# A change to a kernel

A Trainium2 kernel in raw Bass. Each change is traced through the code before it is run; then its result is given, and at the end why.

## The inputs

From the reference program:

~~~python
kernel_name = 'mk_adaln_d1_jaxref_r8_0be8da'
~~~

The reference program's inputs, by name, type and shape:

~~~text
L0_attn_x: float32 [8, 512, 128]
L0_attn_pre_norm_w: float32 [128]
L0_attn_conv_w: float32 [128, 1, 4]
L0_attn_conv_b: float32 [128]
L0_attn_w_a: float32 [128, 128]
L0_attn_w_i: float32 [128, 128]
L0_attn_w_v: float32 [128, 128]
L0_attn_out_proj_w: float32 [128, 128]
L0_attn_decay_bias: float32 [128]
L0_attn_ffn_norm_w: float32 [128]
L0_attn_w_gate_up: float32 [1024, 128]
L0_attn_w_down: float32 [128, 512]
L0_ffn_gamma: float32 [128]
L0_ffn_beta: float32 [128]
L0_ffn_Wr: float32 [128, 8]
L0_ffn_br: float32 [8]
L0_ffn_W1: float32 [8, 128, 512]
L0_ffn_b1: float32 [8, 512]
L0_ffn_W2: float32 [8, 512, 128]
L0_ffn_b2: float32 [8, 128]
L0_c: float32 [8, 128]
L0_wmod: float32 [128, 768]
~~~

## The kernel

This version passes the check below. Parts that the changes do not touch are left out, as marked.

~~~python
import math
from contextlib import ExitStack
import concourse.bass as bass
from concourse import mybir
F32 = mybir.dt.float32
BF16 = mybir.dt.bfloat16
U32 = mybir.dt.uint32
I32 = mybir.dt.int32
ALU = mybir.AluOpType
ACT = mybir.ActivationFunctionType
AX_X = mybir.AxisListType.X
P = 128
CHUNK = 64
TAPS = 4
TOP = 2
WAYS = 2
RING = 8
Y_RING = 4
W1_RING, LAG = 4, 3
LN_EPS = 1e-5
RMS_EPS = 1e-6
A_MIN = 1e-10
LOG_A_MIN = math.log(A_MIN)
OM_MIN = 1e-8
GATE_MIN = 0.25
SA, CA, GA, SB, CB, GB = range(6)
RES, TMP, SCR, CONV, AA, II, OM, LL, CD, EE = range(10)
F_RES, F_TMP, F_SILU, F_XN, F_IN, F_ACT = 0, 1, 2, 4, 5, 6
F_XNT = F_ACT + 3
LN_AT = (0, 2, 2)
def layer_kernel(nc, x, cT, wmod, conv_w, conv_b, pre_w, w_aT, w_iT, w_vT, out_wT, decay_b, ffn_w, w_guT, w_dT,
                 gamma, beta, w_r, b_r, w1, b1_by_feature, w2, b2, ident, scan_mask, iota, partition_id, out):
    B, T, D = x.shape
    E, _, F = w1.shape
    NT = T // P
    TT = B * NT
    G = B // WAYS
    FC = F // P
    GC = w_guT.shape[1] // P // 2
    NC = T // CHUNK
    HALVES = 2
    HT, HB = TT // HALVES, B // HALVES
    HS = -(-((TOP * HT * P + E * (P - 1)) // P) // RING) * RING
    ST = HALVES * HS
    HQ, QN = HS // RING, ST // RING
    assert QN - HQ - 1 == HB
    mods_dram = nc.dram_tensor("mods_scratch", [B, 6 * D], F32, kind="Internal").ap()
    shift_dram = nc.dram_tensor("shift_scratch", [1, E * D], F32, kind="Internal").ap()
    xn_dram = [nc.dram_tensor(f"xn_scratch{h}", [HT * P, D], F32, kind="Internal").ap() for h in range(HALVES)]
    y_dram = [nc.dram_tensor(f"y_scratch{h}", [HS * P, D], F32, kind="Internal").ap() for h in range(HALVES)]
    with ExitStack() as ctx:
        def sb(name, shape, dt=F32):
            return ctx.enter_context(nc.sbuf_tensor(name, shape, dt))
        def sem(name):
            return ctx.enter_context(nc.semaphore(name))
        def sems(name, n):
            return [sem(f"{name}{i}") for i in range(n)]
        banks = [ctx.enter_context(nc.psum_tensor(f"bank{i}", [P, 512], F32)) for i in range(8)]
# ... lines 59 to 98 left out
        before = sb("before", [P, P], BF16)
# ... lines 100 to 113 left out
        def flat(w, a, n, rows=P):
            return work[w][0:rows, a:a + -(-n // T), :].rearrange("p a t -> p (a t)")[:, 0:n]
# ... lines 116 to 179 left out
        DOWN_BANK = (0, 4)
        hr_buf = [buf[:, TMP] for buf in mix_buf]
        def ways(g):
            return () if g is None else range(WAYS)
        def seq(g, p):
            return g * WAYS + p + 1
        def in_rounds(eng, round_of, beside_last=()):
            round_of(0, None, None)
            round_of(1, 0, None)
            with eng.Fori(2, G) as g:
                round_of(g, g - 1, g - 2)
            round_of(None, G - 1, G - 2)
            round_of(None, None, G - 1, beside_last)
        def x_of(g, p):
            return xs[:, bass.ds(g * WAYS + p, 1)].rearrange("p b n d -> p (b n) d")
        def at_place(beside, place):
            if place < len(beside) and beside[place]:
                beside[place]()
        def wait_apart(eng, settled, count, s, value):
            if not isinstance(value, int):
                value = eng.to_reg(value)
            eng.wait_ge(settled, count)
            eng.wait_ge(s, value)
        def after_first(s, n):
            return not isinstance(s, int) or s >= n
        def tiles(ap):
            return ap.rearrange("p (n d) -> p n d", d=D)
        def each_tile(row, n=NT):
            return row.unsqueeze(1).to_broadcast([P, n, row.shape[-1]])
        @block.sync
        def _(sp):
# ... lines 211 to 252 left out
            def store_y(half, q):
                for r in range(RING):
                    sp.wait_ge(y_ready, q * RING + r + 1)
                    sp.dma_start(y_dram[half][bass.ds((q * RING + r - half * HS) * P, P)],
                                 y_sb[r % Y_RING]).then_inc(y_stored[r % Y_RING], 16)
            def store_out(i, h):
                b = i * 2 + h
                sp.wait_ge(out_ready[h], i + 1)
                sp.dma_start(out[bass.ds(b, 1)].rearrange("b t d -> (b t) d").rearrange("(n p) d -> p n d", p=P),
                             tiles(mixed[h])).then_inc(out_stored[h], 16)
            with sp.Fori(0, HQ) as q:
                store_y(0, q)
            store_y(1, HQ)
            with sp.Fori(0, HB // 2) as i:
                for h in range(2):
                    store_y(1, HQ + 1 + i * 2 + h)
                    store_out(i, h)
            with sp.Fori(HB // 2, B // 2) as i:
# ... lines 271 to 275 left out
        def _(pe):
# ... lines 277 to 284 left out
            def turn(src, bank, done):
                for n in range(NT):
                    mm = pe.transpose(banks[bank][:, n * P:(n + 1) * P], src[:, n * P:(n + 1) * P], ident_sb[:])
                mm.then_inc(done, 1)
            def gate_up(g, chunks):
                for p in ways(g):
                    for c in range(GC):
                        if p * GC + c not in chunks:
                            continue
                        pe.wait_ge(hnT_copied, seq(g, p))
                        if p or c >= 2:
                            pe.wait_ge(act_ready, (g * WAYS + p) * GC + c - 1)
                        pe.matmul(banks[4 + 2 * (c % 2)][:], wgu_sb[:, c], turned[p][:],
                                  start=True, stop=True).then_inc(gate_mm, 1)
                        pe.matmul(banks[5 + 2 * (c % 2)][:], wgu_sb[:, GC + c], turned[p][:],
                                  start=True, stop=True).then_inc(up_mm, 1)
            def down(g, p):
                if g is not None:
                    pe.wait_ge(act_ready, (g * WAYS + p) * GC + GC)
                    for n in range(NT):
                        for c in range(GC):
                            mm = pe.matmul(banks[DOWN_BANK[p]][:, n * P:(n + 1) * P],
                                           ffn_buf[p][:, F_ACT + c, n * P:(n + 1) * P],
                                           wd_sb[:, c], start=(c == 0), stop=(c == GC - 1))
                    mm.then_inc(down_mm, 1)
            def turn_group(g, srcs, ready, done, copied):
                for p in ways(g):
                    pe.wait_ge(ready, seq(g, p))
                    if p:
                        pe.wait_ge(copied, seq(g, p - 1))
                    turn(srcs[p], 0, done)
            def round_of(n, a, b, beside=()):
                if b is not None:
                    pe.wait_ge(rows_loaded, 16 * 7)
# ... lines 319 to 326 left out
                gate_up(b, range(GC, GC + 2))
                at_place(beside, 0)
                if a is not None and b is not None:
                    pe.wait_ge(hrT_copied, seq(a, WAYS - 1))
                down(b, 0)
                gate_up(b, range(GC + 2, WAYS * GC))
                down(b, 1)
                at_place(beside, 1)
                for p in ways(a):
                    pe.wait_ge(rec_ready, seq(a, p))
# ... lines 337 to 364 left out
            def ranks(h):
                pe.wait_ge(counts_ready, h + 1)
                pe.wait_ge(*((tokens_ready, h) if h else (x2_ready, B)))
                counts = count_bf[:, h * HT:(h + 1) * HT].rearrange("p t e -> p (t e)")
                pe.matmul(banks[3 - h][:, 0:HT * E], before[:], counts, start=True, stop=True)
                pe.matmul(banks[3 - h][:, HT * E:2 * HT * E], ones_bf[:], counts,
                          start=True, stop=True).then_inc(ranks_mm, 1)
            def table(h):
                to = banks[2 + h][:, 0:2 * HS]
                pe.wait_ge(hot_ready, h + 1)
                pe.matmul(to, ones_bf[:], zeros_bf[:], start=True, stop=False)
                for k in range(TOP):
                    for t in range(HT):
                        pe.matmul(to, hot_slot[:, k, t], token_part[:, k, t].rearrange("p a s -> p (a s)"),
                                  start=False, stop=False)
                pe.matmul(to, ones_bf[:], zeros_bf[:], start=False, stop=True).then_inc(table_full, 1)
            def shift_products():
                pe.wait_ge(b1_relu_ready, 1)
                pe.wait_ge(expert_w_loaded, 32)
                for e in range(E):
                    half, at = divmod(e * D, 512)
                    for c in range(FC):
                        mm = pe.matmul(banks[5 + half][0:1, at:at + D], b1_relu[:, e * FC + c:e * FC + c + 1],
                                       w2_sb[:, e, c], start=(c == 0), stop=(c == FC - 1))
                mm.then_inc(shift_mm, 1)
            def first_table():
                table(0)
                shift_products()
            in_rounds(pe, round_of, (lambda: ranks(0), first_table))
            pe.wait_ge(experts_ready, 1)
            pe.wait_ge(shift_ready, 1)
            def turn_x(pair, par, r):
                s = (pair * 2 + par) * RING + r
                pe.wait_ge(x_gathered[par][r], pair * 16 + 16)
                if after_first(s, 2):
                    pe.wait_ge(xT_copied, s - 1)
                pe.transpose(banks[4 + r % 2][:, 0:P], x_slots[par][r], ident_sb[:]).then_inc(xT_mm, 1)
            def expert(s):
                return pe.value_load(expert_of[0:1, bass.ds(s, 1)], min_val=0, max_val=E - 1)
            def first(pair, par, r):
                s = (pair * 2 + par) * RING + r
                pe.wait_ge(xT_copied, s + 1)
                pe.wait_ge(w1_placed, s + 1)
                if after_first(s, 2):
                    pe.wait_ge(hT_ready, s - 1)
                for c in range(FC):
                    mm = pe.matmul(banks[r % 2][:, c * P:(c + 1) * P], w1_now[r % W1_RING][:, c * P:(c + 1) * P],
                                   xT_sb[r % 2], start=True, stop=True)
                mm.then_inc(hT_mm, 1)
            def second(pair, par, r):
                s = (pair * 2 + par) * RING + r
                e = expert(s)
                pe.wait_ge(hT_ready, s + 1)
                if after_first(s, 2):
                    pe.wait_ge(y_ready, s - 1)
                for c in range(FC):
                    mm = pe.matmul(banks[6 + r % 2][:, 0:D], hT_sb[r % 2][:, c * P:(c + 1) * P],
                                   w2_sb[:, bass.ds(e, 1), c].rearrange("p e d -> p (e d)"),
                                   start=(c == 0), stop=(c == FC - 1))
                mm.then_inc(y_mm, 1)
            def pass_of(s):
                return s // (2 * RING), s // RING % 2, s % RING
# ... lines 427 to 434 left out
            pe.wait_ge(experts_ready, 2)
            with pe.Fori(1, QN // 2) as pair:
                for s in range(2 * RING):
                    for lag, stage in enumerate(stages):
                        before_it, par, r = pass_of(s - lag)
                        stage(pair + before_it if before_it else pair, par, r)
            for s in range(ST, ST + 2):
                for lag, stage in enumerate(stages):
# ... lines 443 to 445 left out
        def _(act):
# ... lines 447 to 452 left out
            def mean_square(g, k, src, ready):
                for p in ways(g):
                    act.wait_ge(ready, seq(g, p))
                    for n in range(NT):
                        ins = nc.scalar.activation(tiles(mix_buf[p][:, (TMP, EE)[k]])[:, n], tiles(src[p])[:, n], ACT.Square,
                                                   scale=D ** -0.5, accum_out=sumsq[k * WAYS + p][:, n:n + 1])
                    ins.then_inc(rms_sum[k], 1)
            def over_rms(g, k, src, done):
                for p in ways(g):
                    act.wait_ge(rms_rstd[k], seq(g, p))
                    for n in range(NT):
                        ins = nc.scalar.activation(tiles(hr_buf[p])[:, n], tiles(src[p])[:, n], ACT.Copy,
                                                   scale=rstd[k * WAYS + p][:, n:n + 1])
                    ins.then_inc(done, 1)
            def silu(g, chunks):
                for p in ways(g):
                    for c in range(GC):
                        if p * GC + c not in chunks:
                            continue
                        act.wait_ge(gate_mm, (g * WAYS + p) * GC + c + 1)
                        if c >= 2:
                            act.wait_ge(act_ready, (g * WAYS + p) * GC + c - 1)
                        nc.scalar.activation(ffn_buf[p][:, F_SILU + c % 2], banks[4 + 2 * (c % 2)][:],
                                             ACT.Silu).then_inc(silu_ready, 1)
            h0, x2 = [h[:] for h in h_next], [buf[:, F_IN] for buf in ffn_buf]
            def round_of(n, a, b, beside=()):
                at_place(beside, 0)
                silu(b, range(2, GC))
                for p in ways(a):
# ... lines 482 to 502 left out
                for p in range(WAYS):
                    silu(b, range(GC + 2 + p, GC + 3 + p))
                    if a is not None:
# ... lines 506 to 508 left out
                        nc.scalar.activation(buf[:, CD], buf[:, CD], ACT.Exp).then_inc(decay, 1)
                at_place(beside, 1)
                mean_square(n, 0, h0, h_ready)
                over_rms(n, 0, h0, hr_ready)
# ... lines 513 to 531 left out
            def softmax_exp(h):
                at = slice(h * HT, (h + 1) * HT)
                act.wait_ge(shifted, h + 1)
                nc.scalar.activation(probs[:, at], probs[:, at], ACT.Exp).then_inc(exp_ready, 1)
            def first_softmax():
                softmax_exp(0)
            def relu_b1():
                act.wait_ge(rows_loaded, 16 * 7)
                act.wait_ge(xg_ready, B)
                nc.scalar.activation(b1_relu, b1_cols[:].rearrange("p e c -> p (e c)"),
                                     ACT.Relu).then_inc(b1_relu_ready, 1)
            in_rounds(act, round_of, (first_softmax, relu_b1))
            softmax_exp(1)
            def copy_x(q, r):
                act.wait_ge(xT_mm, q * RING + r + 1)
                nc.scalar.copy(xT_sb[r % 2], banks[4 + r % 2][:, 0:P]).then_inc(xT_copied, 1)
            def relu_h(q, r):
                s = q * RING + r
                e = act.value_load(expert_of[0:1, bass.ds(s, 1)], min_val=0, max_val=E - 1)
                act.wait_ge(hT_mm, s + 1)
                for c in range(FC):
                    at = slice(c * P, (c + 1) * P)
                    ins = nc.scalar.activation(hT_sb[r % 2][:, at], banks[r % 2][:, at], ACT.Relu,
                                               bias=b1_cols[:, bass.ds(e, 1), c])
                ins.then_inc(hT_ready, 1)
            act.wait_ge(experts_ready, 1)
            for s in range(2 * RING):
                copy_x(*divmod(s, RING))
                if s >= 1:
                    relu_h(*divmod(s - 1, RING))
            act.wait_ge(experts_ready, 2)
            with act.Fori(2, QN) as q:
                for r in range(RING):
                    copy_x(q, r)
                    relu_h(q if r >= 1 else q - 1, (r - 1) % RING)
            relu_h(QN - 1, RING - 1)
        @block.vector
        def _(dve):
# ... lines 570 to 613 left out
            def centred(g, k, src, dst, row_scale):
                for p in ways(g):
                    dve.wait_ge(ln_mv[k], seq(g, p))
                    for n in range(NT):
                        ins = nc.vector.scalar_tensor_tensor(
                            out=tiles(dst(p))[:, n], in0=src(p)[:, n], scalar=mv[LN_AT[k] * WAYS + p][:, n, 0:1],
                            in1=row_scale(p), op0=ALU.subtract, op1=ALU.mult)
                    ins.then_inc(xhat[k], 1)
            def shifted_rows(g, k, dst, row_shift):
                for p in ways(g):
                    dve.wait_ge(ln_rstd[k], seq(g, p))
                    dve.wait_ge(xhat[k], seq(g, p))
                    for n in range(NT):
                        h = tiles(dst(p))[:, n]
                        ins = nc.vector.scalar_tensor_tensor(
                            out=h, in0=h, scalar=rstd[LN_AT[k] * WAYS + p][:, n:n + 1], in1=row_shift(p),
                            op0=ALU.mult, op1=ALU.add)
                    ins.then_inc((h_ready, h2_ready, xn_ready)[k], 1)
            def row(g, p, k):
                return mods[:, bass.ds(g * WAYS + p, 1), k].rearrange("p b d -> p (b d)")
            def gated(g, chunks):
                for p in ways(g):
                    for c in range(GC):
                        if p * GC + c not in chunks:
                            continue
                        dve.wait_ge(silu_ready, (g * WAYS + p) * GC + c + 1)
                        dve.wait_ge(up_mm, (g * WAYS + p) * GC + c + 1)
                        nc.vector.tensor_tensor(ffn_buf[p][:, F_ACT + c], banks[5 + 2 * (c % 2)][:],
                                                ffn_buf[p][:, F_SILU + c % 2], ALU.mult).then_inc(act_ready, 1)
            def feed_out(g, p):
                if g is None:
                    return
                part = tiles(ffn_buf[p][:, F_RES])
                dve.wait_ge(down_mm, seq(g, p))
                dve.wait_ge(h2_free, seq(g, p))
                nc.vector.tensor_tensor(part, tiles(banks[DOWN_BANK[p]][:]),
                                        mods[:, bass.ds(g * WAYS + p, 1), GA].to_broadcast([P, NT, D]),
                                        ALU.mult).then_inc(ffn_gated, 1)
                dve.wait_ge(xg_ready, seq(g, p))
                dve.wait_ge(ffn_gated, seq(g, p))
                nc.vector.tensor_tensor(x_of(g, p), x_of(g, p), part, ALU.add).then_inc(x1_ready, 1)
            def h0(p):
                return h_next[p][:]
            def h2(p):
                return ffn_buf[p][:, F_RES]
            def xn(p):
                return ffn_buf[p][:, F_XN]
            def round_of(n, a, b, beside=()):
                gated(b, range(2))
                at_place(beside, 0)
                for k in range(TAPS):
                    for p in ways(a):
                        y, tap = mix_buf[p][:, CONV], taps[:, TAPS - 1 - k:TAPS - k]
                        h = padded[p][:, TAPS - 1 - k:TAPS - 1 - k + T]
                        if k == 0:
                            dve.wait_ge(hrT_copied, seq(a, p))
                            ins = nc.vector.tensor_scalar(y, h, tap, convb_sb[:], ALU.mult, ALU.add)
                        else:
                            dve.wait_ge(conv_step, (a * TAPS + k - 1) * WAYS + p + 1)
                            ins = nc.vector.scalar_tensor_tensor(out=y, in0=h, scalar=tap, in1=y, op0=ALU.mult,
                                                                 op1=ALU.add)
                        ins.then_inc(conv_step, 1)
                gated(b, range(2, GC))
                at_place(beside, 1)
                stats_of(n, 0, lambda p: x_of(n, p), lambda p: (x_loaded[p], n * 16 + 16))
                for p in ways(a):
                    buf = mix_buf[p]
                    dve.wait_ge(a_ready, seq(a, p))
                    nc.vector.tensor_scalar(buf[:, LL], buf[:, AA], A_MIN, None, ALU.max).then_inc(a_clip, 1)
                    dve.wait_ge(a_sq, seq(a, p))
                    nc.vector.tensor_scalar(buf[:, OM], buf[:, OM], -1.0, -OM_MIN, ALU.add,
                                            ALU.min).then_inc(one_minus, 1)
                    dve.wait_ge(i_ready, seq(a, p))
                    dve.wait_ge(lin_v, seq(a, p))
                    nc.vector.tensor_tensor(buf[:, II], buf[:, II], banks[3][:], ALU.mult).then_inc(iv_ready, 1)
                gated(b, range(GC, GC + 1))
                at_place(beside, 2)
                for p in ways(n):
                    dve.wait_ge(mods_loaded[p], n * 16 + 16)
                if a is not None:
                    dve.wait_ge(res_kept, seq(a, WAYS - 1))
                centred(n, 0, lambda p: x_of(n, p), h0, lambda p: row(n, p, CA))
                gated(b, range(GC + 1, GC + 2))
                at_place(beside, 3)
                for p in ways(a):
                    dve.wait_ge(log_a, seq(a, p))
                    nc.vector.tensor_tensor_scan(mix_buf[p][:, CD], mask_sb[:], mix_buf[p][:, LL], 0.0, ALU.mult,
                                                 ALU.add).then_inc(log_decay, 1)
                for p in ways(a):
                    dve.wait_ge(log_decay, seq(a, p))
                    nc.vector.tensor_scalar(mix_buf[p][:, EE], mix_buf[p][:, CD], LOG_A_MIN, None,
                                            ALU.max).then_inc(log_clip, 1)
                shifted_rows(n, 0, h0, lambda p: row(n, p, SA))
                feed_out(b, 0)
                gated(b, range(GC + 2, GC + 3))
                at_place(beside, 4)
                for p in ways(a):
                    dve.wait_ge(inv_decay, seq(a, p))
                    dve.wait_ge(u_ready, seq(a, p))
                    nc.vector.tensor_tensor(mix_buf[p][:, EE], mix_buf[p][:, EE], mix_buf[p][:, II],
                                            ALU.mult).then_inc(w_ready, 1)
                gated(b, range(GC + 3, WAYS * GC))
                at_place(beside, 5)
                for p in ways(a):
                    dve.wait_ge(w_ready, seq(a, p))
                    nc.vector.tensor_tensor_scan(mix_buf[p][:, LL], mask_sb[:], mix_buf[p][:, EE], 0.0, ALU.mult,
                                                 ALU.add).then_inc(csum_ready, 1)
                for p in ways(a):
                    dve.wait_ge(csum_ready, seq(a, p))
                    dve.wait_ge(decay, seq(a, p))
                    nc.vector.tensor_tensor(end_in[p][:], mix_buf[p][:, CD, CHUNK - 1::CHUNK],
                                            mix_buf[p][:, LL, CHUNK - 1::CHUNK], ALU.mult).then_inc(ends_ready, 1)
                for p in ways(a):
                    dve.wait_ge(ends_ready, seq(a, p))
                    nc.vector.tensor_tensor_scan(state[p][:, 1:], mix_buf[p][:, CD, CHUNK - 1::CHUNK], end_in[p][:],
                                                 0.0, ALU.mult, ALU.add).then_inc(state_ready, 1)
                for p in ways(a):
                    dve.wait_ge(state_ready, seq(a, p))
                    in_chunks = mix_buf[p][:, LL].rearrange("p (c t) -> p c t", t=CHUNK)
                    nc.vector.tensor_tensor(in_chunks, in_chunks,
                                            state[p][:, 0:NC].unsqueeze(2).to_broadcast([P, NC, CHUNK]),
                                            ALU.add).then_inc(with_state, 1)
                stats_of(b, 1, lambda p: x_of(b, p), lambda p: (x1_ready, seq(b, p)), (0,))
                at_place(beside, 6)
                feed_out(b, 1)
                for p in ways(a):
                    dve.wait_ge(proj_mm, seq(a, p))
                    dve.wait_ge(res_kept, seq(a, p))
                    nc.vector.tensor_tensor(ffn_buf[p][:, F_IN], banks[3 - p][:], mix_buf[p][:, RES],
                                            ALU.add).then_inc(x2_ready, 1)
                stats_of(b, 1, lambda p: x_of(b, p), lambda p: (x1_ready, seq(b, p)), (1,))
                centred(b, 1, lambda p: x_of(b, p), h2, lambda p: row(b, p, CB))
                at_place(beside, 7)
                shifted_rows(b, 1, h2, lambda p: row(b, p, SB))
                stats_of(b, 2, lambda p: tiles(h2(p)), lambda p: (h2_ready, seq(b, p)))
                if b is not None:
                    dve.wait_ge(rows_loaded, 16 * 7)
                for p in ways(b):
                    dve.wait_ge(xn_free[p], b * 16 + 16)
                centred(b, 2, lambda p: tiles(h2(p)), xn, lambda p: gamma_row[:])
                shifted_rows(b, 2, xn, lambda p: beta_row[:])
                at_place(beside, 8)
            steps = [0]
            def link(ins):
                steps[0] += 1
                ins.then_inc(dve_step, 1)
                dve.wait_ge(dve_step, steps[0])
            def part_of(h):
                return slice(h * HT, (h + 1) * HT)
            def routing_constants():
                nc.vector.tensor_copy(tile_no[:], iota_sb[:, 0:HT])
                nc.vector.memset(ones_bf[:], 1.0)
                nc.vector.memset(zeros_bf[:], 0.0)
                nc.vector.tensor_scalar(before[:], iota_sb[:], part_sb[:], None, ALU.is_gt)
                link(nc.vector.memset(tile_mask[:], 1.0))
                link(nc.vector.memset(tile_mask[:, :, 0:1], 0.0))
            def softmax(h):
                logits = probs[:, part_of(h)]
                row_m, row_s = row_max[:, part_of(h)], row_sum[:, part_of(h)]
                dve.wait_ge(logits_ready, (h + 1) * G // HALVES)
                link(nc.vector.tensor_tensor(logits, logits, br_row[:].unsqueeze(1).to_broadcast([P, HT, E]), ALU.add))
                link(nc.vector.tensor_reduce(row_m, logits, AX_X, ALU.max))
                nc.vector.tensor_tensor(logits, logits, row_m.unsqueeze(2).to_broadcast([P, HT, E]),
                                        ALU.subtract).then_inc(shifted, 1)
                dve.wait_ge(exp_ready, h + 1)
                link(nc.vector.tensor_reduce(row_s, logits, AX_X, ALU.add))
                link(nc.vector.reciprocal(row_s, row_s))
                link(nc.vector.tensor_tensor(logits, logits, row_s.unsqueeze(2).to_broadcast([P, HT, E]), ALU.mult))
            def best_of(h):
                for t in range(h * HT, (h + 1) * HT):
                    ins = nc.vector.max(best[:, t], probs[:, t])
                link(ins)
                for t in range(h * HT, (h + 1) * HT):
                    ins = nc.vector.max_index(best_at[:, t], best[:, t], probs[:, t])
                link(ins)
            def choose(h):
                dve.wait_ge(xg_ready, B)
                link(nc.vector.tensor_copy(at_f[:, :, part_of(h)], best_at[:, part_of(h), 0:TOP].rearrange("p t k -> p k t")))
                for k in range(TOP):
                    ins = nc.vector.tensor_tensor(chosen[:, k], iota_sb[:, 0:E].unsqueeze(1).to_broadcast([P, HT, E]),
                                                  at_f[:, k, part_of(h)].unsqueeze(2).to_broadcast([P, HT, E]),
                                                  ALU.is_equal)
                link(ins)
                nc.vector.tensor_tensor(count_bf[:, part_of(h)], chosen[:, 0], chosen[:, 1],
                                        ALU.add).then_inc(counts_ready, 1)
            def tile_ends(h):
                one_row = "p e t -> p (e t)"
                dve.wait_ge(ranks_mm, h + 1)
                link(nc.vector.tensor_copy(tile_sum[:].rearrange("p e t -> p t e"),
                                           banks[3 - h][:, HT * E:2 * HT * E].rearrange("p (t e) -> p t e", e=E)))
                link(nc.vector.tensor_tensor_scan(tile_end[:].rearrange(one_row), tile_mask[:].rearrange(one_row),
                                                  tile_sum[:].rearrange(one_row), 0.0, ALU.mult, ALU.add))
            def starts(h):
                link(nc.vector.tensor_scalar(cap_i[:, h], tile_end[:, :, HT - 1], float(P - 1), None, ALU.add))
                link(nc.vector.tensor_scalar(cap_r[:, h], cap_i[:, h], -P, None, ALU.bitwise_and))
                link(nc.vector.tensor_copy(cap_f[:, h], cap_r[:, h]))
                link(nc.vector.tensor_tensor_scan(cap_end[:, h], tile_mask[:, 0, 1:1 + E], cap_f[:, h], 0.0, ALU.mult,
                                                  ALU.add))
                link(nc.vector.tensor_tensor(cap_start[:, h], cap_end[:, h], cap_f[:, h], ALU.subtract))
            def slots(h):
                link(nc.vector.tensor_tensor(tile_end[:], tile_end[:], tile_sum[:], ALU.subtract))
                link(nc.vector.tensor_tensor(tile_end[:], tile_end[:], cap_start[:, h].unsqueeze(2).to_broadcast([P, E, HT]),
                                             ALU.add))
                link(nc.vector.tensor_tensor(rank, banks[3 - h][:, 0:HT * E].rearrange("p (t e) -> p t e", e=E),
                                             tile_end[:].rearrange("p e t -> p t e"), ALU.add))
            def positions(h):
                at = part_of(h)
                for k in range(TOP):
                    ins = nc.vector.tensor_tensor(picked[:, k], chosen[:, k], rank, ALU.mult)
                link(ins)
                link(nc.vector.tensor_reduce(pos_f[:, :, at], picked, AX_X, ALU.add))
                link(nc.vector.tensor_copy(pos[:, :, at], pos_f[:, :, at]))
                nc.vector.tensor_scalar(low_u[:, :, at], pos[:, :, at], P - 1, None, ALU.bitwise_and)
                link(nc.vector.tensor_scalar(high_u[:, :, at], pos[:, :, at], P.bit_length() - 1, None,
                                             ALU.logical_shift_right))
                nc.vector.tensor_copy(low_f[:, :, at], low_u[:, :, at])
                link(nc.vector.tensor_copy(high_f[:, :, at], high_u[:, :, at]))
            def hot_slots(h, k):
                if h and not k:
                    dve.wait_ge(table_full, h)
                nc.vector.tensor_tensor(hot_slot[:, k], iota_sb[:].unsqueeze(1).to_broadcast([P, HT, P]),
                                        low_f[:, k, part_of(h)].unsqueeze(2).to_broadcast([P, HT, P]), ALU.is_equal)
            def hot_tiles(h):
                for k in range(TOP):
                    ins = nc.vector.tensor_tensor(
                        hot_tile[:, k], iota_sb[:, 0:HS].unsqueeze(1).to_broadcast([P, HT, HS]),
                        high_f[:, k, part_of(h)].unsqueeze(2).to_broadcast([P, HT, HS]), ALU.is_equal)
                link(ins)
                for k in range(TOP):
                    nc.vector.tensor_scalar(token_part[:, k, :, 0], hot_tile[:, k], part_sb[:], None, ALU.mult)
                    ins = nc.vector.tensor_tensor(token_part[:, k, :, 1], hot_tile[:, k],
                                                  tile_no[:].unsqueeze(2).to_broadcast([P, HT, HS]), ALU.mult)
                ins.then_inc(hot_ready, 1)
            def tokens(h):
                at = slice(h * HS, (h + 1) * HS)
                dve.wait_ge(table_full, h + 1)
                link(nc.vector.tensor_scalar(token_f[:, at], banks[2 + h][:, HS:2 * HS], float(P), None, ALU.mult))
                nc.vector.tensor_tensor(token_of[:, at], banks[2 + h][:, 0:HS], token_f[:, at],
                                        ALU.add).then_inc(tokens_ready, 1)
            def tile_experts(h):
                link(nc.vector.tensor_scalar(tile_start, iota_sb[0:1, 0:HS], float(P), None, ALU.mult))
                link(nc.vector.tensor_tensor(tile_cmp, cap_end[0:1, h].unsqueeze(1).to_broadcast([1, HS, E]),
                                             tile_start.unsqueeze(2).to_broadcast([1, HS, E]), ALU.is_le))
                link(nc.vector.tensor_reduce(expert_f, tile_cmp, AX_X, ALU.add))
                link(nc.vector.tensor_scalar(expert_c, expert_f, float(E - 1), None, ALU.min))
                nc.vector.tensor_copy(expert_of[:, h * HS:(h + 1) * HS], expert_c).then_inc(experts_ready, 1)
            def shifts():
                dve.wait_ge(shift_mm, 1)
                dve.wait_ge(b2_loaded, 16)
                for half in range(E * D // 512):
                    at = slice(half * 512, (half + 1) * 512)
                    link(nc.vector.tensor_tensor(csum[:, at], banks[5 + half][0:1, :], b2_small[:, at], ALU.add))
                link(nc.vector.tensor_reduce(ctot, csum.rearrange("p (e d) -> p d e", d=D), AX_X, ALU.add))
                link(nc.vector.tensor_tensor(csum, b2_small[:], csum, ALU.subtract))
                nc.vector.tensor_tensor(csum.rearrange("p (e d) -> p e d", d=D), csum.rearrange("p (e d) -> p e d", d=D),
                                        ctot.unsqueeze(1).to_broadcast([1, E, D]), ALU.add).then_inc(shift_ready, 1)
            def first_place():
                routing_constants()
                softmax(0)
            def first_ends():
                tile_ends(0)
                starts(0)
            def first_slots():
                slots(0)
                positions(0)
            def first_tiles():
                hot_slots(0, 1)
                hot_tiles(0)
            def first_tokens():
                tokens(0)
                tile_experts(0)
            in_rounds(dve, round_of, (first_place, lambda: best_of(0), lambda: choose(0), first_ends, first_slots,
                                      lambda: hot_slots(0, 0), first_tiles, first_tokens, shifts))
            def expert(s):
                return dve.value_load(expert_of[0:1, bass.ds(s, 1)], min_val=0, max_val=E - 1)
            def place_w1(q, r):
                s = q * RING + r
                e = expert(s)
                if after_first(s, W1_RING):
                    dve.wait_ge(hT_mm, s + 1 - W1_RING)
                nc.vector.tensor_copy(w1_now[r % W1_RING],
                                      w1_sb[:, bass.ds(e, 1)].rearrange("p e f -> p (e f)")).then_inc(w1_placed, 1)
                return e
            def add_shift(q, r, e):
                s = q * RING + r
                dve.wait_ge(y_mm, s + 1)
                if not after_first(s, 1):
                    dve.wait_ge(shift_loaded, 16)
                    dve.wait_ge(base_ready, B)
                    for p in range(WAYS):
                        dve.wait_ge(xn_free[p], 16 * (G + 1))
                if after_first(s, Y_RING):
                    dve.wait_ge(y_stored[r % Y_RING], (q * (RING // Y_RING) + r // Y_RING) * 16)
                nc.vector.tensor_tensor(y_sb[r % Y_RING], banks[6 + r % 2][:, 0:D],
                                        shift_rows[:, bass.ds(e, 1)].rearrange("p e d -> p (e d)"),
                                        ALU.add).then_inc(y_ready, 1)
            def weigh_first(i, h):
                b = i * 2 + h
                dve.wait_ge(y_gathered[0][h], (i + 1) * (NT * 16))
                dve.wait_ge(out_stored[h], (i + 1) * 16)
                for n in range(NT):
                    ins = nc.vector.tensor_scalar(tiles(mixed[h])[:, n], tiles(y_got[h][0])[:, n],
                                                  best[:, bass.ds(b * NT + n, 1), 0], None, ALU.mult)
                ins.then_inc(mix_first[h], 1)
            def add_second(i, h):
                b = i * 2 + h
                dve.wait_ge(mix_first[h], i + 1)
                dve.wait_ge(y_gathered[1][h], (i + 1) * (NT * 16))
                for n in range(NT):
                    ins = nc.vector.scalar_tensor_tensor(
                        out=tiles(mixed[h])[:, n], in0=tiles(y_got[h][1])[:, n],
                        scalar=best[:, bass.ds(b * NT + n, 1), 1], in1=tiles(mixed[h])[:, n], op0=ALU.mult,
                        op1=ALU.add)
                ins.then_inc(mix_both[h], 1)
            def gate(i, h):
                dve.wait_ge(mix_both[h], i + 2)
                nc.vector.tensor_tensor(tiles(mixed[h]), tiles(mixed[h]),
                                        mods[:, bass.ds(i * 2 + h, 1), GB].to_broadcast([P, NT, D]),
                                        ALU.mult).then_inc(mix_gated[h], 1)
            def add_base(i, h):
                dve.wait_ge(mix_gated[h], i + 1)
                nc.vector.tensor_tensor(tiles(mixed[h]), tiles(mixed[h]),
                                        xs[:, bass.ds(i * 2 + h, 1)].rearrange("p b n d -> p (b n) d"),
                                        ALU.add).then_inc(out_ready[h], 1)
            mix_steps = (weigh_first, add_second, gate, add_base)
            def ring_pass(q, beside=()):
                experts = []
                for r in range(RING):
                    experts.append(place_w1(q, r))
                    if r >= LAG:
                        add_shift(q, r - LAG, experts[r - LAG])
                    elif after_first(q, 1):
                        add_shift(q - 1, r - LAG + RING, expert(q * RING + r - LAG))
                    at_place(beside, r)
            ring_pass(0, (lambda: softmax(1), lambda: best_of(1), lambda: choose(1), None, lambda: tile_ends(1),
                          lambda: starts(1), lambda: slots(1), lambda: positions(1)))
            ring_pass(1, (lambda: tile_experts(1), lambda: hot_slots(1, 0), None, lambda: hot_slots(1, 1),
                          None, lambda: hot_tiles(1)))
            tokens(1)
            with dve.Fori(2, HQ + 1) as q:
                ring_pass(q)
            with dve.Fori(0, HB // 2) as i:
                for h in range(2):
                    ring_pass(HQ + 1 + i * 2 + h, [
                        (lambda step=mix_steps[r // 2]: step(i, h)) if r % 2 else None for r in range(RING)])
            for r in range(RING - LAG, RING):
                add_shift(QN - 1, r, expert((QN - 1) * RING + r))
            with dve.Fori(HB // 2, B // 2) as i:
                for h in range(2):
                    for step in mix_steps:
                        step(i, h)
        @block.gpsimd
        def _(pool):
            pool.wait_ge(consts_set, 1)
            def inverse_root(g, part, src, eps, start, mid, done):
                for p in ways(g):
                    at = part * WAYS + p
                    pool.wait_ge(start, seq(g, p))
                    nc.gpsimd.tensor_tensor(var_eps[at][:], src[at], eps[:], ALU.add).then_inc(mid, 1)
                for p in ways(g):
                    at = part * WAYS + p
                    pool.wait_ge(mid, seq(g, p))
                    nc.gpsimd.tensor_tensor(rstd[at][:], var_eps[at][:], neg_half[:], ALU.pow).then_inc(done, 1)
            def layer_norm(g, k):
                inverse_root(g, LN_AT[k], [m[:, :, 1] for m in mv], ln_eps, ln_mv[k], ln_var[k], ln_rstd[k])
            def rms_norm(g, k):
                inverse_root(g, k, [m[:] for m in sumsq], rms_eps, rms_sum[k], rms_var[k], rms_rstd[k])
            def row(g, p, k):
                return mods[:, bass.ds(g * WAYS + p, 1), k].to_broadcast([P, NT, D])
            def round_of(n, a, b, beside=()):
                layer_norm(n, 0)
                for p in ways(a):
                    pool.wait_ge(scale_in, seq(a, p))
                    pool.wait_ge(iv_ready, seq(a, p))
                    nc.gpsimd.tensor_tensor(mix_buf[p][:, II], mix_buf[p][:, II], mix_buf[p][:, OM],
                                            ALU.mult).then_inc(u_ready, 1)
                for p in ways(a):
                    pool.wait_ge(with_state, seq(a, p))
                    pool.wait_ge(decay, seq(a, p))
                    nc.gpsimd.tensor_tensor(mix_buf[p][:, AA], mix_buf[p][:, LL], mix_buf[p][:, CD],
                                            ALU.mult).then_inc(rec_ready, 1)
                rms_norm(n, 0)
                rms_norm(a, 1)
                layer_norm(b, 1)
                at_place(beside, 0)
                layer_norm(b, 2)
                at_place(beside, 1)
                for p in ways(b):
                    pool.wait_ge(h2_ready, seq(b, p))
                    nc.gpsimd.tensor_tensor(tiles(ffn_buf[p][:, F_TMP]), tiles(ffn_buf[p][:, F_RES]), row(b, p, GB),
                                            ALU.mult).then_inc(h2_free, 1)
                for p in ways(b):
                    wait_apart(pool, consts_set, 1, h2_free, seq(b, p) + WAYS)
                    nc.gpsimd.tensor_tensor(x_of(b, p), x_of(b, p), tiles(ffn_buf[p][:, F_TMP]),
                                            ALU.add).then_inc(base_ready, 1)
                for p in ways(a):
                    pool.wait_ge(x2_ready, seq(a, p))
                    nc.gpsimd.tensor_tensor(tiles(mix_buf[p][:, II]), tiles(ffn_buf[p][:, F_IN]), row(a, p, GA),
                                            ALU.mult).then_inc(x2_gated, 1)
                for p in ways(a):
                    wait_apart(pool, consts_set, 1, x2_gated, seq(a, p))
                    nc.gpsimd.tensor_tensor(x_of(a, p), x_of(a, p), tiles(mix_buf[p][:, II]),
                                            ALU.add).then_inc(xg_ready, 1)
            half = RING // 2
            def gather_x(half_no, pair, par, h):
                q = pair * 2 + par
                at, gathered = x_at[:, par, h], x_gathered[par][h * half:(h + 1) * half]
                if after_first(q, 2):
                    for r in range(half):
                        pool.wait_ge(gathered[r], pair * 16)
                    pool.wait_ge(xT_mm, (q - 2) * RING + (h + 1) * half)
                nc.gpsimd.tensor_copy(at, token_of[:, bass.ds(q * RING + h * half, half)]).then_inc(x_at_ready, 1)
                wait_apart(pool, tokens_ready, 1, x_at_ready, q * 2 + h + 1)
                for r in range(half):
                    pool.indirect_dma_start(
                        x_slots[par][h * half + r], None, xn_dram[half_no],
                        bass.IndirectOffsetOnAxis(ap=at[:, r:r + 1], axis=0)).then_inc(gathered[r], 16)
            def first_rows():
                pool.wait_ge(tokens_ready, 1)
                for p in range(WAYS):
                    pool.wait_ge(xn_free[p], 16 * (G // 2 + 1))
                gather_x(0, 0, 0, 0)
            in_rounds(pool, round_of, (first_rows, lambda: gather_x(0, 0, 0, 1)))
            def gather_y(half_no, i, h, k):
                at = y_at[:, h]
                if k == 0:
                    pool.wait_ge(mix_both[h], i + 1)
                    nc.gpsimd.tensor_copy(at.rearrange("p (k n) -> p k n", k=TOP),
                                          pos[:, :, bass.ds((i * 2 + h) * NT, NT)]).then_inc(pos_at_ready[h], 1)
                    wait_apart(pool, tokens_ready, 1, pos_at_ready[h], i + 1)
                for n in range(NT):
                    pool.indirect_dma_start(
                        tiles(y_got[h][k])[:, n], None, y_dram[half_no],
                        bass.IndirectOffsetOnAxis(ap=at[:, k * NT + n:k * NT + n + 1], axis=0)
                    ).then_inc(y_gathered[k][h], 16)
            pool.wait_ge(xn_ready, B)
            pool.wait_ge(base_ready, B)
            for h in range(2):
                gather_x(0, 0, 1, h)
            with pool.Fori(1, HQ // 2) as pair:
                for par in range(2):
                    for h in range(2):
                        gather_x(0, pair, par, h)
            if HQ % 2:
                for h in range(2):
                    gather_x(0, HQ // 2, 0, h)
            pool.wait_ge(tokens_ready, 2)
            for p in range(WAYS):
                pool.wait_ge(xn_free[p], 16 * (G + 1))
            for q in range(HQ, HQ + 2):
                for h in range(2):
                    gather_x(1, *divmod(q, 2), h)
            for r in range(Y_RING):
                pool.wait_ge(y_stored[r], (HS // Y_RING) * 16)
            for b in range(HB):
                for k in range(TOP):
                    gather_y(0, *divmod(b, 2), k)
                if HQ + 2 + b < QN:
                    for h in range(2):
                        gather_x(1, *divmod(HQ + 2 + b, 2), h)
            for r in range(Y_RING):
                pool.wait_ge(y_stored[r], (ST // Y_RING) * 16)
            with pool.Fori(HB // 2, B // 2) as i:
                for h in range(2):
                    for k in range(TOP):
                        gather_y(1, i, h, k)
def kernel(**inputs):
    import numpy as _np
    import concourse.bacc as _bacc
    from concourse.bass_utils import run_bass_kernel_spmd as _run
    def a(name):
        return _np.asarray(inputs["L0_" + name])
    def rows(v, n):
        return v.reshape(n, -1)
    w1, w2, b1 = a("ffn_W1"), a("ffn_W2"), a("ffn_b1")
    E, D, F = w1.shape
    T = a("attn_x").shape[1]
    arrays = {
        "x": a("attn_x"),
        "cT": a("c").T,
        "wmod": a("wmod"),
        "conv_w": a("attn_conv_w")[:, 0, :],
        "conv_b": rows(a("attn_conv_b"), D),
        "pre_w": rows(a("attn_pre_norm_w"), D),
        "w_aT": a("attn_w_a").T,
        "w_iT": a("attn_w_i").T,
        "w_vT": a("attn_w_v").T,
        "out_wT": a("attn_out_proj_w").T,
        "decay_b": rows(a("attn_decay_bias"), D),
        "ffn_w": rows(a("attn_ffn_norm_w"), D),
        "w_guT": a("attn_w_gate_up").T,
        "w_dT": a("attn_w_down").T.reshape(-1, P, D).transpose(1, 0, 2),
        "gamma": rows(a("ffn_gamma"), 1),
        "beta": rows(a("ffn_beta"), 1),
        "w_r": a("ffn_Wr"),
        "b_r": rows(a("ffn_br"), 1),
        "w1": w1,
        "b1_by_feature": b1.reshape(E, F // P, P).transpose(2, 0, 1),
        "w2": w2.reshape(E, F // P, P, D).transpose(2, 0, 1, 3),
        "b2": rows(a("ffn_b2"), 1),
        "ident": _np.eye(P, dtype=_np.float32),
        "scan_mask": (_np.arange(T) % CHUNK != 0).astype(_np.float32).reshape(1, T),
        "iota": _np.arange(P, dtype=_np.float32).reshape(1, P),
        "partition_id": _np.arange(P, dtype=_np.float32).reshape(P, 1),
    }
    nc = _bacc.Bacc("TRN2", target_bir_lowering=False, num_devices=1)
    given, aps = {}, {}
    for name, v in arrays.items():
        v = _np.ascontiguousarray(v)
        given[f"in_{name}"] = v
        aps[name] = nc.dram_tensor(f"in_{name}", v.shape, mybir.dt.from_np(v.dtype), kind="ExternalInput").ap()
    shape = a("attn_x").shape
    aps["out"] = nc.dram_tensor("out_0", shape, F32, kind="ExternalOutput").ap()
    layer_kernel(nc, **aps)
    r = _run(nc, [given], core_ids=[0])
    return r.results[0]["out_0"]
~~~

## The check

Each version is built for the chip and then run in the instruction-level simulator with its race detector on. The run must end, and the outputs must be finite and agree with the reference within bounds. A version can fail by a data race, a semaphore race, a deadlock, NaN or inf, wrong values, a read of memory that it has not written, or a refusal by the build. The simulator fills memory that was never written with NaN and refuses most reads of bytes that still belong to an earlier tile.

## Change 1, to the kernel above

~~~diff
--- before.py
+++ after.py
@@ -877,13 +877,13 @@
                 slots(0)
                 positions(0)
             def first_tiles():
-                hot_slots(0, 1)
                 hot_tiles(0)
             def first_tokens():
                 tokens(0)
                 tile_experts(0)
+                shifts()
             in_rounds(dve, round_of, (first_place, lambda: best_of(0), lambda: choose(0), first_ends, first_slots,
-                                      lambda: hot_slots(0, 0), first_tiles, first_tokens, shifts))
+                                      lambda: hot_slots(0, 0), lambda: hot_slots(0, 1), first_tiles, first_tokens))
             def expert(s):
                 return dve.value_load(expert_of[0:1, bass.ds(s, 1)], min_val=0, max_val=E - 1)
             def place_w1(q, r):
@@ -955,7 +955,7 @@
             with dve.Fori(0, HB // 2) as i:
                 for h in range(2):
                     ring_pass(HQ + 1 + i * 2 + h, [
-                        (lambda step=mix_steps[r // 2]: step(i, h)) if r % 2 else None for r in range(RING)])
+                        (lambda step=mix_steps[r - 4]: step(i, h)) if r >= 4 else None for r in range(RING)])
             for r in range(RING - LAG, RING):
                 add_shift(QN - 1, r, expert((QN - 1) * RING + r))
             with dve.Fori(HB // 2, B // 2) as i:
@@ -995,9 +995,8 @@
                 rms_norm(n, 0)
                 rms_norm(a, 1)
                 layer_norm(b, 1)
+                layer_norm(b, 2)
                 at_place(beside, 0)
-                layer_norm(b, 2)
-                at_place(beside, 1)
                 for p in ways(b):
                     pool.wait_ge(h2_ready, seq(b, p))
                     nc.gpsimd.tensor_tensor(tiles(ffn_buf[p][:, F_TMP]), tiles(ffn_buf[p][:, F_RES]), row(b, p, GB),
@@ -1032,8 +1031,9 @@
                 pool.wait_ge(tokens_ready, 1)
                 for p in range(WAYS):
                     pool.wait_ge(xn_free[p], 16 * (G // 2 + 1))
-                gather_x(0, 0, 0, 0)
-            in_rounds(pool, round_of, (first_rows, lambda: gather_x(0, 0, 0, 1)))
+                for h in range(2):
+                    gather_x(0, 0, 0, h)
+            in_rounds(pool, round_of, (first_rows,))
             def gather_y(half_no, i, h, k):
                 at = y_at[:, h]
                 if k == 0:
@@ -1068,9 +1068,8 @@
             for b in range(HB):
                 for k in range(TOP):
                     gather_y(0, *divmod(b, 2), k)
-                if HQ + 2 + b < QN:
-                    for h in range(2):
-                        gather_x(1, *divmod(HQ + 2 + b, 2), h)
+                    if HQ + 2 + b < QN:
+                        gather_x(1, *divmod(HQ + 2 + b, 2), k)
             for r in range(Y_RING):
                 pool.wait_ge(y_stored[r], (ST // Y_RING) * 16)
             with pool.Fori(HB // 2, B // 2) as i:
~~~

### Trace

1. The diff in order.
 - DVE places in the last round: `hot_slots(0, 1)` gets place 6, `hot_tiles(0)` moves from 6 to 7, `tokens(0)`/`tile_experts(0)` from 7 to 8, with `shifts()` behind them. Touched: hot_slot, hot_tile, token_part, token_of, expert_of, csum, banks 2, 5 and 6, and hot_ready, table_full, tokens_ready, experts_ready, shift_ready.
 - `ring_pass` steps move from r = 1, 3, 5, 7 to r = 4, 5, 6, 7. Touched: mixed, y_got, and the mix_* and out_ready semaphores.
 - Pool `round_of`: `layer_norm(b, 2)` moves before place 0, and place 1 goes.
 - Pool `first_rows`: both `gather_x(0, 0, 0, h)` calls now sit in one place.
 - Pool half-1 loop: gather_y k=0, gather_x h=0, gather_y k=1, gather_x h=1.

2. Place counts. The DVE tuple has nine entries: first_place, best_of, choose, first_ends, first_slots, two hot_slots, first_tiles, first_tokens. DVE calls places 0 to 8, so nothing is dropped. The pool tuple has one entry for its single remaining place. The PE and ACT tuples keep two each.

3. Does the later `hot_ready` close a cycle with PE? PE meets `table(0)` at its place 1, after `down(b, 1)`, and waits `hot_ready` 1. DVE reaches place 7 after `feed_out(b, 1)`, which waits `down_mm` seq(G-1, 1); `down(b, 1)` precedes place 1 on PE. It also waits `h2_free` seq(b, p), fed by an earlier pool round, as the pool's own `seq(b, p) + WAYS` shows. `centred(b, 1)` waits ln_mv[1], which is statistics work (stats_of is left out). No printed wait there depends on PE work behind `table(0)`.

4. Between places 7 and 8, DVE needs ln_rstd[1], ln_rstd[2] and xn_free. Pool gives ln_rstd[1] and ln_rstd[2] from the two `layer_norm` calls, both now before `first_rows`. This is essential: with `layer_norm(b, 2)` still behind `pool.wait_ge(tokens_ready, 1)`, DVE would stop in `shifted_rows(b, 2)` before place 8, where tokens_ready is raised. The third hunk moves it, so the cycle does not form. xn_free at b = G-1 asks for 16·G, the previous round's store.

5. At place 8, `tokens(0)` waits `table_full` 1, which PE posts before `shift_products`. `shifts()` waits `shift_mm`, which needs b1_relu_ready; ACT's `relu_b1` waits `xg_ready` B, finished by the pool in the preceding round for a = G-1. Neither needs pool work after `first_rows`. The last round ends.

6. Data for the moved DVE pieces. `hot_slots(0, 1)` reads low_f. `positions(0)` writes low_f before the linked `high_f` copy, and the link waits on that later instruction of the same strict-FIFO engine. Both hot_slot parts and token_part precede the instruction that carries `hot_ready`, so PE reads completed data. `tokens(0)` writes token_of and only then raises tokens_ready; `tile_experts(0)` and `shifts()` keep their order and their links.

7. Could scratch views collide at the later places? hot_slot, hot_tile, token_part, token_f and csum may be views of `work`; those lines are left out. In the last round a is None, so the printed mix_buf stages do not run. PE now reads token_part beside `shifted_rows(b, 1)` and the xn steps, which write F_RES and F_XN. An overlap with those would be a fault, but no printed line shows one.

8. Bank 2 is now read by `tokens(0)` after `xn_ready`. Which bank the following PE logits work uses is left out. The printed next writer, `ranks(1)` into banks[2], waits `(tokens_ready, 1)`, so it is ordered behind the read. Banks 5 and 6 were already read at place 8 by `shifts()`.

9. `first_rows`: the x_at_ready targets are q·2+h+1 = 1 then 2, posted in that order. The gathers use separate semaphores x_gathered[0][0..3] and [4..7]. x_at halves are distinct. token_of is ordered by tokens_ready, and xn_dram[0] rows by `xn_free[p], 16 * (G // 2 + 1)`. Both gathers issue no earlier relative to DVE than before, since tokens_ready itself is later. The later gathers start at q = 1, so none is lost or repeated.

10. The mix steps: r = 4, 5, 6, 7 index mix_steps 0 to 3, and the default argument binds `step`. Each step waits for its predecessor: mix_first i+1, mix_both i+2, mix_gated i+1. The offset of one in mix_both agrees with the pool's `mix_both[h], i+1`, which lets the first gather_y go on an initial increment. The two instructions that now lie nearer to each other on DVE are therefore still separated by a completion wait.

11. store_out(b) follows store_y of pass HQ+1+b, whose r = 5..7 are produced by `add_shift` in the next DVE pass at r = 0..2 (for the last b, by the loop behind the passes). No mix step precedes r = 4 there. At r = 4, `weigh_first` needs the store of b-2 on the same h; SP reaches that store without anything from the present pass. At r = 7, add_shift for slot 4 waits on slot 0's store, behind store_out of the previous b, whose out_ready came at the previous pass's r = 7. It closes.

12. The pool loop: gather_x h=0 now stands ahead of gather_y k=1. For b, q = HQ+2+b and it waits `xT_mm` ≥ (HQ+b)·8+4. DVE waits for gather_y k=1 at r = 5 of pass HQ+1+b, after place_w1 there needed hT_mm ≥ (HQ+1+b)·8+2, which is beyond that transpose count. So gather_x h=0 is satisfied. For h=1 the target is (HQ+b)·8+8, also below it.

13. The other way round: x for pass HQ+2+b is issued in iteration b, whose k=0 waits for add_second of b-2. That ran in DVE pass HQ+b-1 at r = 5, needing x from iteration b-3 or the two passes gathered before the loop. First trip b = 0: mix_both is at its initial 1, and passes HQ and HQ+1 are already gathered. Middle trip: as above. Last trip b = HB-1: HQ+2+b = HQ+HB+1 = QN, so the guard skips gather_x and both gather_y calls run.

14. Buffer reuse in that loop: x_at is rewritten only after its four `gathered[r]` reach pair·16, and x_slots only after xT_mm shows them read. y_at is copied at k=0 only, after mix_both, and k=1 reads columns NT to 2NT-1 of the same copy. The x_at_ready targets stay in order.

15. Forecast: a pass. The riskiest new wait is `tokens_ready` raised after `shifted_rows(b, 2)`; it is closed by moving `layer_norm(b, 2)` ahead of place 0. The riskiest new access is the later read of bank 2 and the later life of token_part; `tokens_ready` in `ranks(1)` and `table_full` close the printed users. What remains is aliasing in the lines left out.

Verdict before the run: it passes the check (chance of passing: 77 in 100).

### Result

The version passed the check.

## Why change 1 passed

A near version deadlocked:

~~~text
DeadlockException: Deadlock detected!
simulate(): machine quiescent with 18 timeline(s) still parked — deadlock:
  Core 0: DVE waits for PL, PL waits for DVE.
  The program has branches, so an instruction said to be still to come may never run.
  Core 0: DVE is stuck at I-5387 (EventSemaphore, just before kernel.py:628): ln_rstd2 (Sem131) is 6 and must be >= 7. PL I-7666 (TensorTens
~~~

From that version to this one:

~~~diff
--- before.py
+++ after.py
@@ -996,7 +996,6 @@
                 rms_norm(a, 1)
                 layer_norm(b, 1)
+                layer_norm(b, 2)
                 at_place(beside, 0)
-                layer_norm(b, 2)
-                at_place(beside, 1)
                 for p in ways(b):
                     pool.wait_ge(h2_ready, seq(b, p))
@@ -1033,6 +1032,7 @@
                 for p in range(WAYS):
                     pool.wait_ge(xn_free[p], 16 * (G // 2 + 1))
-                gather_x(0, 0, 0, 0)
-            in_rounds(pool, round_of, (first_rows, lambda: gather_x(0, 0, 0, 1)))
+                for h in range(2):
+                    gather_x(0, 0, 0, h)
+            in_rounds(pool, round_of, (first_rows,))
             def gather_y(half_no, i, h, k):
                 at = y_at[:, h]
~~~

In this change DVE raises `tokens_ready` at place 8, behind `shifted_rows(b, 2, xn, ...)`, which runs `dve.wait_ge(ln_rstd[k], seq(g, p))`. The pool's place 0 is `first_rows`, which begins with `pool.wait_ge(tokens_ready, 1)`. The pool must therefore post ln_rstd[2] for the last round before place 0. `layer_norm(b, 2)` ahead of `at_place(beside, 0)` does that.

The near version differs in the printed pool lines: `layer_norm(b, 2)` came after place 0. There the pool waited for the token list, DVE waited for ln_rstd[2], and the token list came later in DVE's own program. The message names this: `ln_rstd2` is 6 and must be >= 7, "DVE waits for PL, PL waits for DVE". Since seq(3, 0) = 3·2 + 0 + 1 = 7, this is round b = 3, way 0; 6 is seq(2, 1). That b = 3 is the last round, and that the pool's stop is the `tokens_ready` wait, is likely; the message is cut off before that.

In the kernel before the change `layer_norm(b, 2)` also followed place 0. It was protected because `first_tokens` ran at DVE place 7, ahead of `shifted_rows(b, 1, ...)` and the last round's waits for ln_rstd[2]. The deciding rule, that each engine meets its waits in program order, comes from the code and the message.

The trace in hindsight. The forecast was right. Step 4 decided it: with `layer_norm(b, 2)` behind the token wait, DVE "would stop in `shifted_rows(b, 2)` before place 8", which is the near version's stop. Recounted: nine DVE places; 8-slot passes give (HQ+b)·8+4 and +8, both below (HQ+1+b)·8+2; HQ+2+(HB-1) = QN by the assert.

Steps 3, 7 and 8 leaned on left-out statistics, aliasing and logits lines; bank 6 also needs E·D above 512, which the printed shapes give (8 · 128). Step 10's initial increment is inferred from the counts. The pass settles these doubts for this run in the simulator, not for a chip.

To carry over. When work that raises a semaphore is moved later on one engine, list every wait that engine now meets first, and check that the engine waiting for that semaphore posts what those waits need before its own wait.
